# A change to a kernel

A Trainium2 kernel in raw Bass. Each change is traced through the code before it is run; then its result is given, and at the end why.

## The inputs

From the reference program:

~~~python
kernel_name = 'mk_adaln_ffn_d1_seqx_r4_30d875'
~~~

The reference program's inputs, by name, type and shape:

~~~text
x: float32 [2, 1024, 256]
cond_1024: float32 [2, 256]
L0_cond_weight: float32 [256, 256]
L0_ffn_router_w: float32 [8, 256]
L0_ffn_router_b: float32 [8]
L0_ffn_lang_w: float32 [4, 256]
L0_ffn_lang_b: float32 [4]
L0_ffn_w1: float32 [8, 256, 1024]
L0_ffn_b1: float32 [8, 1024]
L0_ffn_w2: float32 [8, 1024, 256]
L0_ffn_b2: float32 [8, 256]
~~~

## The kernel

This version passes the check below. Parts that the changes do not touch are left out, as marked.

~~~python
from contextlib import ExitStack
import concourse.bass as bass
from concourse import mybir
F32, F16 = mybir.dt.float32, mybir.dt.float16
F8 = mybir.dt.float8e4
BF16 = mybir.dt.bfloat16
I16, I32, U32 = mybir.dt.int16, mybir.dt.int32, mybir.dt.uint32
ALU, ACT, AX = mybir.AluOpType, mybir.ActivationFunctionType, mybir.AxisListType
ON_PE, ON_DVE = mybir.EngineType.PE, mybir.EngineType.DVE
RED = bass.bass_isa.ReduceOp
P = 128
NB, SEQ, D = 2, 1024, 256
E, L, F = 8, 4, 1024
NR = E + L
N = NB * SEQ
T = N // P
TB = T // NB
K = 2
NT = N * K // P + E - 1
KD, KF = D // P, F // P
GH = KF // 2
ROW = D + E
ROW16 = 2 * ROW
EPS = 1e-8
HALF = KD * F
SLOTS = 4
RING = 3
ROWS = 5
# ... lines 29 to 35 stand in the diff
GROUPS = 5
NH = 2 * RING
BIG = 1e30
FIELD_SCALE = 268 - 64
FIELD_GELU = 27
FIELD_MAX = 254
ULP = float(1 << 23)
ROUND = 1.5 * ULP
FIELD_H = 389 - 127
FIELD_HB = 267
FIELD_O = 113 + 64
C_GELU, C_H, C_O, C_P, NCUR = KF, KF + 1, KF + 2, KF + 3, KF + 4
def adaln_moe(nc, x, cond, cw, rw, rb, lw, lb, w1, b1, w2, b2, out):
# ... lines 49 to 54 left out
    with ctx:
        def sb(name, shape, dt=F32):
            return ctx.enter_context(nc.sbuf_tensor(name, shape, dt))
        def sem(name):
            return ctx.enter_context(nc.semaphore(name))
        wsp = sb("wsp", [P, E, 4 * HALF], F16)
        stage = sb("stage", [P, 4, HALF])
        pay = sb("pay", [P, T * ROW])
        onehot = sb("onehot", [P, K * T * P], F16)
        b2bc = sb("b2bc", [P, E, D])
        junk = sb("junk", [P, 4 * D], F8)
        rows = sb("rows", [P, ROWS, ROW])
        scratch = wsp[:, E - 2, :].bitcast(F32)
        xin_flat = wsp[:, E - 1, :].bitcast(F32)
        xin = xin_flat.rearrange("p (t d) -> p t d", t=T)
        at = [0]
        def carve(n):
            at[0] += n
            assert at[0] <= 2 * HALF
            return scratch[:, at[0] - n:at[0]]
        W = carve(KD * D).rearrange("p (k d) -> p k d", k=KD)
        WT = carve(KD * D).rearrange("p (o i) -> p o i", o=KD)
        Wsq = carve(KD * D).rearrange("p (k d) -> p k d", k=KD)
        Wyr = carve(NB * KD * WIDTH_Y).rearrange("p (b k n) -> p b k n", b=NB, k=KD)
# ... lines 79 to 86 stand in the diff
        iota = wsp[:, 4, 0:P * K * T].bitcast(I16).rearrange("p (s c) -> p s c", c=K * T)
        tilehot = wsp[:, 4, P * K * T:(P + NT) * K * T].rearrange("p (n c) -> p n c", c=K * T)
        first = sb("first", [P, E], I32)
        home = sb("home", [P, E], I32)
        tok1 = sb("tok1", [P, K * T], I32)
        tok16 = sb("tok16", [P, K * T], F16)
        padi = sb("padi", [P, 1], I32)
        padf = sb("padf", [P, 1])
        te = sb("te", [1, NT], I32)
# ... lines 96 to 99 left out
        biasr = sb("biasr", [P, NR])
        R = sb("R", [P, KD, NR])
# ... lines 102 to 104 left out
        b1r = rows[0:E * KF, 2, 0:P]
        tab = sb("tab", [P, E, NCUR])
        cur = sb("cur", [P, RING, NCUR])
# ... lines 108 to 111 left out
        gjunk = sb("gjunk", [P, 2, P], F8)
        ysum = sb("ysum", [P, T // 4])
        ysm = sb("ysm", [P, 1])
        ymax = sb("ymax", [P, 1])
# ... lines 116 to 122 stand in the diff
        yg = sb("yg", [P, 2])
        s1 = sb("s1", [P, 8, T])
        M16 = sb("M16", [P, T, E], F16)
        Mt = sb("Mt", [P, E], F16)
        tl = sb("tl", [P, 4, L + E])
        base = sb("base", [P, 3, E])
        tli = sb("tli", [P, 2, E], I32)
        tef = sb("tef", [1, NT - E])
# ... lines 131 to 162 stand in the diff
        w_in = [sem(f"w_in{i}") for i in range(max(PLACE) + 1)]
        b2_in = sem("b2_in"); pads_out = sem("pads_out"); x_copied = sem("x_copied"); y_written = sem("y_written")
        p_written = sem("p_written")
# ... lines 166 to 172 stand in the diff
        lang_in = sem("lang_in"); lang_exp = sem("lang_exp"); gap_in = sem("gap_in"); gap_exp = sem("gap_exp")
        picked = sem("picked"); p_ready = sem("p_ready"); counted = sem("counted"); ranked = sem("ranked")
        tile_hot = sem("tile_hot"); hot_ready = sem("hot_ready"); mapped = sem("mapped"); idx_ready = sem("idx_ready")
        te_ready = sem("te_ready")
        gram_done = sem("gram_done"); w_sq = sem("w_sq"); w_psum = sem("w_psum"); w_scaled = sem("w_scaled"); w_t = sem("w_t")
        w_high = sem("w_high"); w_split = sem("w_split")
        tab_ready = sem("tab_ready"); field_h = sem("field_h"); field_o = sem("field_o")
        dve_step = sem("dve_step"); cur_ready = sem("cur_ready")
# ... lines 181 to 187 stand in the diff
            if n % 2 == 0:
                return [wsp[:, e, s * HALF:(s + 1) * HALF].rearrange("p (c d) -> p c d", d=D) for s in range(2)]
            both = wsp[:, e, 2 * HALF:4 * HALF].rearrange("p (c s d) -> p c s d", c=KF, s=2)
            return [both[:, :, s, :] for s in range(2)]
# ... lines 192 to 222 left out
        def _(sp):
            sp.dma_start(condr[:, :], cond.rearrange("b (k p) -> (b k) p", p=P)).then_inc(cond_in, 16)
            sp.dma_start(W, cw.rearrange("(k p) d -> p k d", p=P)).then_inc(cw_in, 16)
            sp.dma_start(RL[0:E, :], rw).then_inc(rl_in, 16)
            sp.dma_start(RL[E:NR, :], lw).then_inc(rl_in, 16)
            for c in range(4):
                sp.dma_start(xin[:, 4 * c:4 * c + 4, :], x_tiles[:, 4 * c:4 * c + 4, :]).then_inc(x_in[c], 16)
            def load_weights(n):
                if earlier(n):
                    wait_split(sp, earlier(n)[-1])
                src = (w1_v if n % 2 == 0 else w2_v)[n // 2]
                dst = staged(n).rearrange("p (k a) d -> p k (a d)", k=KD if n % 2 == 0 else KF)
                sp.dma_start(dst, src).then_inc(w_in[PLACE[n]], 16)
            for n in range(4):
                load_weights(n)
            sp.wait_ge(xt_psum, T // 2)
# ... lines 239 to 244 stand in the diff
            for c in range(4):
                sp.wait_ge(y_split, 4 * c + 4)
                sp.dma_start(y_tiles[:, 4 * c:4 * c + 4, 0:D], payv[:, 4 * c:4 * c + 4, 0:D]).then_inc(y_written, 16)
            load_weights(6)
            load_weights(7)
            load_weights(8)
# ... lines 251 to 261 stand in the diff
        def _(pool):
            g = nc.gpsimd
            g.memset(warm[:, :], 0.0).then_inc(warm_ready, 1)
            g.memset(ones[:, :], 1.0).then_inc(ones_ready, 1)
            g.memset(ident[:, :], 0.0).then_inc(ident_set, 1)
            pool.wait_ge(ident_set, 1)
            g.affine_select(out=ident[:, :], in_=ident[:, :], compare_op=ALU.not_equal, fill=1.0, base=0,
                            pattern=[[-1, P]], channel_multiplier=1).then_inc(ident_ready, 1)
            g.memset(tri[:, :], 1.0).then_inc(consts, 1)
            g.memset(ones32[:, :], 1.0).then_inc(consts, 1)
            g.iota(first[:, :], pattern=[[-1, E]], base=E, channel_multiplier=0).then_inc(consts, 1)
            g.iota(home[:, :], pattern=[[P, E]], base=0, channel_multiplier=0).then_inc(consts, 1)
            g.iota(tok1[:, :], pattern=[[0, K], [P, T]], base=1, channel_multiplier=1).then_inc(consts, 1)
            g.iota(padi[:, :], pattern=[[0, 1]], base=N + 1, channel_multiplier=1).then_inc(consts, 1)
            g.iota(tiles_i[:, :, :], pattern=[[1, NT - E], [0, E]], base=0, channel_multiplier=0).then_inc(consts, 1)
            g.iota(te[:, 0:E], pattern=[[1, E]], base=0, channel_multiplier=0).then_inc(consts, 1)
            g.memset(lpp[:, :, L:L + 1], 0.0).then_inc(consts, 1)
            g.memset(tl[:, :, 0:L], 0.0).then_inc(consts, 1)
            g.memset(rows[:, 0, :], 0.0).then_inc(zero_ready, 1)
            pool.wait_ge(consts, 10)
            g.affine_select(out=tri[:, :], in_=tri[:, :], compare_op=ALU.is_gt, fill=0.0, base=0,
# ... lines 283 to 293 stand in the diff
                                     ).then_inc(gathered[j % ROWS], 16)
            pool.wait_ge(y_written, 16 * 4)
            pool.wait_ge(p_written, 16)
            pool.wait_ge(pads_out, 32)
            pool.wait_ge(idx_ready, 1)
            for j in range(ROWS):
                gather(j)
            for j in range(NT):
                if j + ROWS < NT:
# ... lines 303 to 307 left out
                pool.wait_ge(o_ready, j + 1)
                if j:
                    pool.wait_ge(added, 16 * j)
                g.indirect_dma_start(out=out, out_offset=bass.IndirectOffsetOnAxis(ap=idx[:, j:j + 1], axis=0),
                                     in_=outb[:, j % RING, :], in_offset=None,
                                     compute_op=ALU.add).then_inc(added, 16)
            pool.wait_ge(added, 16 * NT)
        @block.tensor
        def _(pe):
            mm, tr = nc.tensor.matmul, nc.tensor.transpose
            def keep_warm(n, bank, width):
# ... lines 319 to 329 stand in the diff
                    last = tr(ps[:, 0, (o * KD + k) * P:(o * KD + k + 1) * P], W[:, k, o * P:(o + 1) * P], ident[:, :])
            last.then_inc(wt_psum, 1)
            pe.wait_ge(sq_ready, 1)
            for o in range(KD):
                for k in range(KD):
                    last = mm(ps[:, 2, o * NB:(o + 1) * NB], Wsq[:, k, o * P:(o + 1) * P], ysq[:, k, :],
                              start=(k == 0), stop=(k == KD - 1))
            last.then_inc(v_psum, 1)
            def transpose_x(q):
                if q % 2 == 0:
                    pe.wait_ge(x_in[q // 2], 16)
                if q >= 2:
                    pe.wait_ge(xt_ready, q - 1)
                for t in range(2):
                    for k in range(KD):
# ... lines 345 to 358 stand in the diff
                    last = mm(ps[:, 3, b * D + o * P:b * D + (o + 1) * P],
                              dcol[:, o, b:b + 1].broadcast_to([P, P]), ident[:, :], start=True, stop=True)
            last.then_inc(d_psum, 1)
            pe.wait_ge(rd_ready, 1)
            pe.wait_ge(wt_ready, 1)
            for k in range(KD):
                for o in range(KD):
# ... lines 366 to 377 stand in the diff
                last.then_inc(y_psum, 1)
            def gram(g):
# ... lines 380 to 386 stand in the diff
                    at = n % 2 * P
                    for c in range(HALF // P):
                        cols = half[:, c * P:(c + 1) * P, 1]
                        last = mm(ps[:, gram_bank(g), at:at + P], cols, cols, start=(c == 0), stop=(c == HALF // P - 1))
                last.then_inc(gram_done, 1)
            def sum_squares(g):
                pe.wait_ge(w_sq, 2 * g + 2)
                mm(ps[:, gram_bank(g), WS:WS + 2], ones32[:, :], wsum[:, 2 * g:2 * g + 2], start=True,
                   stop=True).then_inc(w_psum, 1)
            pe.wait_ge(consts, 10)
            pe.wait_ge(consts2, 3)
# ... lines 398 to 419 stand in the diff
            mm(ps[:, 2, 0:T * E], tri[:, :], M16[:, :, :].rearrange("p t e -> p (t e)"), start=True, stop=False)
            for t in range(T - 1):
                last = mm(ps[:, 2, (t + 1) * E:T * E].rearrange("p (a e) -> p a e", e=E), ones[:, :],
                          M16[:, t:t + 1, :].broadcast_to([P, T - 1 - t, E]), start=False, stop=(t == T - 2))
            last.then_inc(ranked, 1)
            gram(3)
            sum_squares(3)
            pe.wait_ge(hot_ready, 1)
            for c in range(K * T):
                last = mm(ps[:, MB, 0:NT], ohv[:, :, c], tilehot[:, :, c], start=(c == 0), stop=(c == K * T - 1))
            last.then_inc(mapped, 1)
            gram(4)
# ... lines 432 to 447 stand in the diff
                steps = [(0, 0, 0), (0, 0, 1), (0, 1, 0), (0, 1, 1), (1, 0, 0), (1, 1, 0)]
                for q, (w, k, part) in enumerate(steps):
# ... lines 450 to 465 stand in the diff
                    j, g = up
                    if j < E:
                        wait_split(pe, 2 * j)
                    if g == 0:
                        pe.wait_ge(x_split, j + 1)
                if down is not None:
# ... lines 472 to 474 left out
                    pe.wait_ge(h_split, 2 * j + g + 1)
# ... lines 476 to 482 left out
                if down is not None and down[1] == 1:
                    down_last.then_inc(l2_done, 1)
# ... lines 485 to 500 left out
        def _(act):
            a = nc.scalar
            act.dma_start(b1r[:, :], b1.rearrange("e (c p) -> (e c) p", p=P)).then_inc(b1_in, 16)
            act.dma_start(biasr[:, 0:E], rb.rearrange("(a n) -> a n", a=1).broadcast_to([P, E])).then_inc(bias_in, 16)
            act.dma_start(biasr[:, E:NR], lb.rearrange("(a n) -> a n", a=1).broadcast_to([P, L])).then_inc(bias_in, 16)
            act.wait_ge(warm_ready, 1)
            a.activation(warm[:, :], warm[:, :], ACT.Sqrt)
            act.wait_ge(wt_psum, 1)
# ... lines 509 to 524 stand in the diff
                    act.wait_ge(gram_done, g + 1)
                    if n >= 2:
                        act.wait_ge(w_sq, n - 1)
                    at = n % 2 * P
                    a.activation(gjunk[:, n % 2, :], ps[:, gram_bank(g), at:at + P], ACT.Relu,
# ... lines 530 to 536 stand in the diff
                act.wait_ge(w_scaled, n // 2 + 1)
                a.activation(parts_of(n)[0], staged(n), ACT.Copy, scale=wscale[:, n:n + 1]).then_inc(w_high, 1)
# ... lines 539 to 558 stand in the diff
            gram_sums(4)
# ... lines 560 to 567 stand in the diff
                             scale=cur[:, j % RING, C_H:C_H + 1]).then_inc(h_high1 if g else h_high0, 1)
            def gelus(j, g):
                if g == 0:
                    act.wait_ge(cur_ready, j + 1)
                act.wait_ge(l1_done, 2 * j + g + 1)
                if j:
                    act.wait_ge(h_split, 2 * j + g - 1)
                for c in range(GH):
                    cc = g * GH + c
                    last = a.activation(h32[:, g, c * P:(c + 1) * P], ps[:, HB + (2 * j + g) % RING, c * P:(c + 1) * P],
                                        ACT.Gelu, bias=cur[:, j % RING, cc:cc + 1],
                                        scale=cur[:, j % RING, C_GELU:C_GELU + 1])
                last.then_inc(gelu_done, 1)
                if g == 0 or j < EARLY:
                    high_h(j, g)
            def weigh(j):
                r = j % RING
                act.wait_ge(o_read, j + 1)
                a.activation(outb[:, r, :], outb[:, r, :], ACT.Copy, scale=cur[:, r, C_P:NCUR]).then_inc(o_ready, 1)
# ... lines 587 to 606 left out
        def _(dve):
            v = nc.vector
            steps = [0]
            def step(ins):
                steps[0] += 1
                ins.then_inc(dve_step, 1)
                dve.wait_ge(dve_step, steps[0])
# ... lines 614 to 618 left out
            dve.wait_ge(cond_psum, 1)
            step(v.tensor_scalar(ys[:, :, :], ps[:, 7, 0:NB * KD].rearrange("p (b k) -> p k b", b=NB), D ** -0.5, None,
                                 ALU.mult))
            v.tensor_tensor(ysq[:, :, :], ys[:, :, :], ys[:, :, :], ALU.mult).then_inc(sq_ready, 1)
            dve.wait_ge(v_psum, 1)
            v.tensor_scalar(dv[:, 0, :], ps[:, 2, 0:KD * NB], EPS, None, ALU.add).then_inc(v_ready, 1)
# ... lines 625 to 632 left out
            v.tensor_tensor(dcol[:, :, :].rearrange("p o b -> p (o b)"), dv[:, 2, :], dv[:, 3, :],
                            ALU.mult).then_inc(d_ready, 1)
            dve.wait_ge(d_ready, 1)
            for b in range(NB):
                last = v.tensor_tensor(Rd[:, :, b, :], R[:, :, :], dcol[:, :, b:b + 1].broadcast_to([P, KD, NR]), ALU.mult)
            last.then_inc(rd_ready, 1)
            dve.wait_ge(d_psum, 1)
            for b in range(NB):
                for k in range(KD):
                    v.scalar_tensor_tensor(out=Wyr[:, b, k, 0:D], in0=W[:, k, :], scalar=ys[:, k, b:b + 1],
                                           in1=ps[:, 3, b * D:(b + 1) * D], op0=ALU.mult, op1=ALU.mult)
            dve.wait_ge(wr_psum, 1)
            wr = ps[:, 4, 0:KD * NB * NR].rearrange("p (k b n) -> p b k n", k=KD, b=NB)
            for b in range(NB):
                last = v.tensor_tensor(Wyr[:, b, :, D:], wr[:, b, :, :], ys[:, :, b:b + 1].broadcast_to([P, KD, NR]), ALU.mult)
            last.then_inc(wyr_ready, 1)
# ... lines 649 to 657 stand in the diff
            step(v.tensor_scalar(yg[:, 1:2], yt[:, :], -1.0, float(FIELD_H), ALU.mult, ALU.add))
            def scale_weights(g):
                n = 2 * g
                dve.wait_ge(w_psum, g + 1)
                step(v.tensor_scalar(wround[:, n:n + 2], ps[:, gram_bank(g), WS:WS + 2].bitcast(I32), 2.0 ** -24, ROUND,
                                     ALU.mult, ALU.add))
                v.tensor_scalar(wscale[:, n:n + 2].bitcast(I32), wround[:, n:n + 2], -ULP,
                                (FIELD_SCALE + 1 + ROUND) * ULP, ALU.mult, ALU.add).then_inc(w_scaled, 1)
                v.tensor_scalar(wt[:, n:n + 2], wround[:, n:n + 2], -(ROUND + 1), 1.0, ALU.add, ALU.mult).then_inc(w_t, 1)
            def split_low(n):
                hi, lo = parts_of(n)
# ... lines 669 to 695 stand in the diff
            step(v.tensor_reduce(s1[:, 1, :], le[:, :, :], AX.X, ALU.add))
            step(v.reciprocal(s1[:, 2, :], s1[:, 1, :]))
            step(v.tensor_tensor(lpp[:, :, 0:L], le[:, :, :], over(s1[:, 2, :], L), ALU.mult))
            step(v.tensor_tensor(le[:, :, :], lpp[:, :, 0:L], lpp[:, :, 1:L + 1], ALU.add))
            for q in range(E // L):
                last = v.scalar_tensor_tensor(out=route[:, :, q * L:(q + 1) * L], in0=le[:, :, :], scalar=0.1,
                                              in1=route[:, :, q * L:(q + 1) * L], op0=ALU.mult, op1=ALU.add)
            step(last)
            def pick(k, logits, m):
                step(v.tensor_reduce(s1[:, m, :], logits, AX.X, ALU.max))
                step(v.tensor_tensor(eq[:, :, :], logits, over(s1[:, m, :], E), ALU.is_equal))
                step(v.tensor_tensor(eq[:, :, :], eq[:, :, :],
                                     first[:, :].rearrange("p (a e) -> p a e", a=1).broadcast_to([P, T, E]), ALU.mult))
# ... lines 709 to 714 stand in the diff
            step(v.tensor_tensor(M16[:, :, :], oh[:, 0, :, :], oh[:, 1, :, :], ALU.add))
            with nc.allow_low_precision(reason="counts of at most 16"):
                v.tensor_reduce(Mt[:, :], M16[:, :, :].rearrange("p t e -> p e t"), AX.X, ALU.add).then_inc(picked, 1)
            v.tensor_tensor(s1[:, 4, :], s1[:, 7, :], s1[:, 6, :], ALU.subtract).then_inc(gap_in, 1)
            scale_weights(1)
            scale_weights(2)
            dve.wait_ge(counted, 1)
            step(v.tensor_scalar(tli[:, 0, :], ps[:, 3, 0:E], float(P - 1), None, ALU.add))
            step(v.tensor_scalar(tli[:, 1, :], tli[:, 0, :], 7, None, ALU.logical_shift_right))
# ... lines 724 to 735 left out
            v.tensor_tensor(payv[:, :, D:ROW], eq[:, :, :], r2[:, :, :], ALU.add).then_inc(p_ready, 1)
# ... lines 737 to 753 left out
            def every(q, n):
                return slot[:, q:q + 1, :].broadcast_to([P, n, K * T])
            dve.wait_ge(iota_ready, 1)
            v.tensor_tensor(tilehot[:, :, :], iota[:, 0:NT, :], every(1, NT), ALU.is_equal).then_inc(tile_hot, 1)
            v.tensor_tensor(ohv[:, :, :], iota[:, :, :], every(2, P), ALU.is_equal)
            dve.wait_ge(tile_hot, 1)
            v.tensor_tensor(tilehot[:, :, :], tilehot[:, :, :], tok16[:, :].rearrange("p (a c) -> p a c", a=1).broadcast_to(
                [P, NT, K * T]), ALU.mult).then_inc(hot_ready, 1)
            scale_weights(3)
            step(v.tensor_tensor(cmp[:, :, :], tiles_i[:, :, :],
# ... lines 764 to 772 stand in the diff
                                   op0=ALU.add, op1=ALU.add).then_inc(idx_ready, 1)
            wt2 = wt[:, :].rearrange("p (e w) -> p e w", w=2)
            def tables(e0, e1):
                n = e0 - GROUPS + 2 if e0 else 1
                dve.wait_ge(w_t, e1)
                v.tensor_scalar(tab[:, e0:e1, C_GELU].bitcast(I32), wt2[:, e0:e1, 0], yg[:, 0:1], ULP, ALU.add, ALU.mult)
                v.scalar_tensor_tensor(out=fld[:, 0, e0:e1], in0=wt2[:, e0:e1, 0], scalar=yg[:, 1:2],
                                       in1=nfb[:, e0:e1], op0=ALU.subtract, op1=ALU.max).then_inc(field_h, 1)
                dve.wait_ge(field_h, n)
                v.tensor_scalar(tab[:, e0:e1, C_H].bitcast(I32), fld[:, 0, e0:e1], -ULP, None, ALU.mult)
                v.scalar_tensor_tensor(out=fld[:, 1, e0:e1], in0=wt2[:, e0:e1, 1], scalar=float(FIELD_O),
                                       in1=fld[:, 0, e0:e1], op0=ALU.add, op1=ALU.add).then_inc(field_o, 1)
                dve.wait_ge(field_o, n)
                v.tensor_scalar(tab[:, e0:e1, C_O].bitcast(I32), fld[:, 1, e0:e1], 1.0, ULP, ALU.max,
                                ALU.mult).then_inc(tab_ready, 1)
# ... lines 788 to 795 stand in the diff
                    dve.wait_ge(o_ready, j - RING + 1)
                if j < E:
                    dve.wait_ge(tab_ready, max(j - GROUPS + 2, 1))
                dve.wait_ge(t_done, j + 1)
                v.tensor_copy(cur[:, r, 0:C_P], tab[:, bass.ds(e, 1), 0:C_P].rearrange("p a c -> p (a c)"))
                v.tensor_copy(cur[:, r, C_P:NCUR], rows[:, j % ROWS, bass.ds(e + D, 1)]).then_inc(cur_ready, 1)
            def parts_of_h(j, g):
                return [hsp[:, (2 * j + g) % NH, part, :, :].rearrange("p c n -> p (c n)") for part in range(2)]
            def high_h(j):
                dve.wait_ge(gelu_done, 2 * j + 2)
                v.tensor_scalar(parts_of_h(j, 1)[0], h32[:, 1, :], cur[:, j % RING, C_H:C_H + 1], None,
                                ALU.mult).then_inc(h_high1, 1)
            def low_h(j, g):
                hi, lo = parts_of_h(j, g)
                dve.wait_ge(h_high1 if g else h_high0, j + 1)
                v.scalar_tensor_tensor(out=lo, in0=h32[:, g, :], scalar=cur[:, j % RING, C_H:C_H + 1], in1=hi,
                                       op0=ALU.mult, op1=ALU.subtract).then_inc(h_split, 1)
            def rows_out(j):
                r, e = j % RING, expert(j)
                if j == 0:
                    dve.wait_ge(b2_in, 16)
                dve.wait_ge(l2_done, j + 1)
                if j >= RING:
# ... lines 819 to 825 stand in the diff
            expert_table(0)
            expert_table(1)
            split_low(2)
# ... lines 829 to 831 left out
            for j in range(NT):
                if j >= EARLY:
# ... lines 834 to 868 left out
~~~

## The check

Each version is built for the chip and then run in the instruction-level simulator with its race detector on. The run must end, and the outputs must be finite and agree with the reference within bounds. A version can fail by a data race, a semaphore race, a deadlock, NaN or inf, wrong values, a read of memory that it has not written, or a refusal by the build. The simulator fills memory that was never written with NaN and refuses most reads of bytes that still belong to an earlier tile. The race detector takes semaphore waits and drains, with what follows from them, as order. Queue order serves between TensorE's matmuls and transposes, except in the row-tile case below; on another engine it does not order a compute instruction's write after an earlier compute instruction's read, whatever the distance. It also counts as data races, when nothing orders them, two engines on one PSUM bank and 32-partition quadrant, reads included; two matmuls from different row tiles of one tiling mode into one bank and quadrant; and two Pool instructions in which different Q7 cores both read or both write the same 16 partitions, the cores being counted from each operand's start partition. A wait on an engine's compute instruction covers its earlier compute instructions. Most reads of SBUF or PSUM bytes last written under another tensor's name are refused, padding included.

## Change 1, to the kernel above

~~~diff
--- before.py
+++ after.py
@@ -29,7 +29,7 @@
 WARM = 12
 PLACE = (0, 1, 2, 3, 4, 5, 6, 7, 8, 9, 0, 2, 4, 5, 1, 3)
 LOW_ORDER = (0, 2, 1, 4, 3, 6, 5, 8, 7, 10, 9, 12, 11, 14, 13, 15)
-BANKS_Y = 6
+BANKS_Y = 5
 WIDTH_Y = D + NR
 EARLY = 8
 BATCH = 8
@@ -79,8 +79,8 @@
         payv = pay[:, :].rearrange("p (t r) -> p t r", t=T)
         payh = pay[:, :].bitcast(F16).rearrange("p (t r) -> p t r", t=T)
         xT = payv[:, :, 0:D]
+        y_words = payh[:, :, 0:2 * D].rearrange("p t (n s) -> p t n s", s=2)
         ident = sb("ident", [P, P])
-        ident16 = sb("ident16", [P, P], F16)
         tri = sb("tri", [P, P], F16)
         ones = sb("ones", [P, P], F16)
         ones32 = sb("ones32", [P, P])
@@ -116,7 +116,7 @@
         yt = sb("yt", [P, 1], I32)
         yscale = sb("yscale", [P, 1])
         bmx = sb("bmx", [P, E])
-        bmax = sb("bmax", [P, E])
+        bm8 = sb("bm8", [E, 1])
         bfield = sb("bfield", [P, E], I32)
         fld = sb("fld", [P, 2, E])
         nfb = sb("nfb", [P, E])
@@ -131,32 +131,35 @@
         slot = sb("slot", [P, 3, K * T], I16)
         idx = sb("idx", [P, NT], U32)
         warm = sb("warm", [P, 1])
+        work = wsp[:, 4, (P + NT) * K * T:].bitcast(F32)
         route_at = [0]
         def share(*shape):
             n = 1
             for q in shape:
                 n *= q
             route_at[0] += n
-            assert route_at[0] <= E * D
-            flat = b2bc[:, :, :].rearrange("p e d -> p (e d)")[:, route_at[0] - n:route_at[0]]
+            assert route_at[0] <= 2 * HALF - (P + NT) * K * T // 2
+            flat = work[:, route_at[0] - n:route_at[0]]
             return flat.rearrange("p (t e) -> p t e", t=shape[0]) if len(shape) == 2 else flat.rearrange(
                 "p (k t e) -> p k t e", k=shape[0], t=shape[1])
         lg, lpp, le = share(T, NR), share(T, L + 1), share(T, L)
-        cmp, tiles_i = share(NT - E, E)[0:1], share(NT - E, E)[0:1].bitcast(I32)
+        tiles_i = share(NT - E, E)[0:1].bitcast(I32)
         padv = share(1, NT)[:, 0, :]
         eq, r2, oh = share(T, E), share(T, E), share(K, T, E)
         own = share(K, T, E)
+        cmp = own[0:1].rearrange("p k t e -> p (k t e)")[:, 0:(NT - E) * E].rearrange("p (n e) -> p n e", e=E)
         h32 = pay[:, 0:2 * GH * P].rearrange("p (g n) -> p g n", g=2)
         hsp = pay[:, 2 * GH * P:2 * GH * P + NH * GH * P].bitcast(F16).rearrange(
             "p (h s c n) -> p h s c n", h=NH, s=2, c=GH)
         ohv = onehot[:, :].rearrange("p (s c) -> p s c", s=P)
-        xsp = onehot[:, 0:RING * 2 * D].rearrange("p (r s k n) -> p r s k n", r=RING, s=2, k=KD)
+        xwords = onehot[:, 0:RING * 2 * D].bitcast(F32).rearrange("p (r n) -> p r n", r=RING)
+        xsp = onehot[:, 0:RING * 2 * D].rearrange("p (r k n s) -> p r k n s", r=RING, k=KD, s=2)
         outb = onehot[:, RING * 2 * D:RING * 4 * D].bitcast(F32).rearrange("p (r n) -> p r n", r=RING)
         ps = ctx.enter_context(nc.psum_tensor("ps", [P, 8, 512], F32))
-        HB, OB, XB, MB = 0, 3, 6, 4
-        YMAX, YS, WS = 256, 384, 400
+        HB, OB, XB, MB, SB = 0, 3, 6, 4, 5
+        YMAX, YS, BM, BS, WS = 0, 128, 192, 384, 400
         ones_ready = sem("ones_ready"); ident_set = sem("ident_set"); ident_ready = sem("ident_ready")
-        ident16_ready = sem("ident16_ready"); warm_ready = sem("warm_ready"); zero_ready = sem("zero_ready")
+        warm_ready = sem("warm_ready"); zero_ready = sem("zero_ready")
         consts = sem("consts"); iota_ready = sem("iota_ready"); consts2 = sem("consts2")
         cond_in = sem("cond_in"); cw_in = sem("cw_in"); rl_in = sem("rl_in"); b1_in = sem("b1_in"); bias_in = sem("bias_in")
         x_in = [sem(f"x_in{c}") for c in range(4)]
@@ -166,7 +169,7 @@
         cond_psum = sem("cond_psum"); wt_psum = sem("wt_psum"); wt_ready = sem("wt_ready"); rl_psum = sem("rl_psum")
         sq_ready = sem("sq_ready"); v_psum = sem("v_psum"); v_ready = sem("v_ready"); v_root = sem("v_root")
         d_ready = sem("d_ready"); rd_ready = sem("rd_ready"); d_psum = sem("d_psum"); wr_psum = sem("wr_psum")
-        wyr_ready = sem("wyr_ready"); b1_psum = sem("b1_psum"); b1_ready = sem("b1_ready"); b1_max = sem("b1_max")
+        wyr_ready = sem("wyr_ready"); b1_psum = sem("b1_psum"); b1_ready = sem("b1_ready"); b1_max = sem("b1_max"); bm_psum = sem("bm_psum"); bs_psum = sem("bs_psum"); nfb_ready = sem("nfb_ready")
         xt_psum = sem("xt_psum"); xt_ready = sem("xt_ready"); x_sq = sem("x_sq"); ym_ready = sem("ym_ready")
         ym_psum = sem("ym_psum"); y_max = sem("y_max"); ys_psum = sem("ys_psum"); ys_ready = sem("ys_ready")
         y_psum = sem("y_psum"); y_high = sem("y_high"); y_split = sem("y_split"); lg_read = sem("lg_read")
@@ -181,7 +184,7 @@
         gathered = [sem(f"gathered{r}") for r in range(ROWS)]
         t_done = sem("t_done"); x_split = sem("x_split")
         l1_done = sem("l1_done"); gelu_done = sem("gelu_done"); h_high0 = sem("h_high0"); h_high1 = sem("h_high1")
-        h_split = sem("h_split"); l2_done = sem("l2_done"); o_read = sem("o_read"); o_ready = sem("o_ready")
+        h_split = sem("h_split"); l2_done = sem("l2_done"); o_sum = sem("o_sum"); o_read = sem("o_read"); o_ready = sem("o_ready")
         added = sem("added")
         def parts_of(n):
             e = n // 2
@@ -239,6 +242,8 @@
             sp.wait_ge(x_sq, 4)
             load_weights(4)
             load_weights(5)
+            sp.dma_start(b2bc[:, :, :].rearrange("p e d -> p (e d)"),
+                         b2.rearrange("(a e) d -> a (e d)", a=1).broadcast_to([P, E * D])).then_inc(b2_in, 16)
             sp.wait_ge(zero_ready, 1)
             sp.dma_start(y_rows[N:N + P, :], rows[:, 0, :]).then_inc(pads_out, 16)
             sp.dma_start(out[N:N + P, :], rows[:, 0, 0:D]).then_inc(pads_out, 16)
@@ -251,11 +256,10 @@
             load_weights(9)
             sp.wait_ge(p_ready, 1)
             sp.dma_start(y_tiles[:, :, D:ROW], payv[:, :, D:ROW]).then_inc(p_written, 16)
+            for j in range(RING):
+                sp.wait_ge(gathered[j], 16)
             for b in range(NB):
                 sp.dma_start(out[b * SEQ:(b + 1) * SEQ, :], x[b]).then_inc(x_copied, 16)
-            sp.wait_ge(idx_ready, 1)
-            sp.dma_start(b2bc[:, :, :].rearrange("p e d -> p (e d)"),
-                         b2.rearrange("(a e) d -> a (e d)", a=1).broadcast_to([P, E * D])).then_inc(b2_in, 16)
             for n in (10, 11, 14, 12, 15, 13):
                 load_weights(n)
         @block.gpsimd
@@ -283,11 +287,8 @@
                             pattern=[[1, P]], channel_multiplier=-1).then_inc(consts2, 1)
             g.tensor_copy(padf[:, :], padi[:, :]).then_inc(consts2, 1)
             g.tensor_copy(tok16[:, :], tok1[:, :]).then_inc(consts2, 1)
-            pool.wait_ge(ident_ready, 1)
-            g.tensor_copy(ident16[:, :], ident[:, :]).then_inc(ident16_ready, 1)
+            pool.wait_ge(wyr_ready, 1)
             g.iota(iota[:, :, :], pattern=[[1, P], [0, K * T]], base=0, channel_multiplier=0).then_inc(iota_ready, 1)
-            pool.wait_ge(b1_ready, 1)
-            g.partition_all_reduce(bmax[:, :], bmx[:, :], P, RED.max).then_inc(b1_max, 1)
             def gather(j):
                 g.indirect_dma_start(out=rows[:, j % ROWS, :], out_offset=None, in_=y_rows,
                                      in_offset=bass.IndirectOffsetOnAxis(ap=idx[:, j:j + 1], axis=0)
@@ -319,11 +320,11 @@
                 for _ in range(n):
                     mm(ps[:, bank, 512 - width:512], ones[:, :], ones[:, 0:1].broadcast_to([P, width]), start=True, stop=True)
             pe.wait_ge(ones_ready, 1)
-            keep_warm(6, 5, 256)
+            keep_warm(8, 5, 256)
             pe.wait_ge(ident_ready, 1)
             pe.wait_ge(cond_in, 16)
             tr(ps[:, 7, 0:NB * KD], condr[:, :], ident[0:NB * KD, 0:NB * KD]).then_inc(cond_psum, 1)
-            keep_warm(4, 5, 256)
+            keep_warm(5, 5, 256)
             pe.wait_ge(cw_in, 16)
             for o in range(KD):
                 for k in range(KD):
@@ -345,14 +346,16 @@
                         last = tr(ps[:, 6 + q % 2, (t * KD + k) * P:(t * KD + k + 1) * P],
                                   xin[:, 2 * q + t, k * P:(k + 1) * P], ident[:, :])
                 last.then_inc(xt_psum, 1)
+            pe.wait_ge(cond_psum, 1)
+            pe.wait_ge(sq_ready, 1)
+            transpose_x(0)
+            transpose_x(1)
             pe.wait_ge(rl_in, 32)
             for k in range(KD):
                 last = tr(ps[:, 1, k * NR:(k + 1) * NR], RL[:, k * P:(k + 1) * P], ident[0:NR, 0:NR])
             last.then_inc(rl_psum, 1)
-            pe.wait_ge(cond_psum, 1)
-            pe.wait_ge(sq_ready, 1)
-            transpose_x(0)
-            transpose_x(1)
+            transpose_x(2)
+            transpose_x(3)
             pe.wait_ge(d_ready, 1)
             for b in range(NB):
                 for o in range(KD):
@@ -366,12 +369,11 @@
                     last = mm(ps[:, 4, k * NB * NR:(k + 1) * NB * NR], WT[:, o, k * P:(k + 1) * P],
                               Rd[:, o, :, :].rearrange("p b n -> p (b n)"), start=(o == 0), stop=(o == KD - 1))
             last.then_inc(wr_psum, 1)
-            for q in range(2, T // 2):
-                transpose_x(q)
+            transpose_x(4)
             def rows_of_y(t):
                 pe.wait_ge(xt_ready, t // 2 + 1)
                 if t >= BANKS_Y:
-                    pe.wait_ge(lg_read, (t - BANKS_Y) // 2 + 1)
+                    pe.wait_ge(lg_read, t - BANKS_Y + 1)
                 for k in range(KD):
                     last = mm(ps[:, t % BANKS_Y, 0:WIDTH_Y], xT[:, t, k * P:(k + 1) * P], Wyr[:, t // TB, k, :],
                               start=(k == 0), stop=(k == KD - 1))
@@ -380,7 +382,7 @@
                 if g >= 2:
                     pe.wait_ge(w_scaled, g - 1)
                 if g == 1:
-                    pe.wait_ge(lg_read, BANKS_Y)
+                    pe.wait_ge(nfb_ready, 1)
                 for n in (2 * g, 2 * g + 1):
                     pe.wait_ge(w_in[PLACE[n]], 16 * (len(earlier(n)) + 1))
                     half = staged_flat(n).bitcast(BF16).rearrange("p (a two) -> p a two", two=2)
@@ -398,22 +400,30 @@
             pe.wait_ge(wyr_ready, 1)
             for t in range(T):
                 rows_of_y(t)
-                if t == 5:
+                if t in (1, 3, 5):
+                    transpose_x(5 + t // 2)
+                if t == 2:
                     pe.wait_ge(ym_ready, 1)
-                    tr(ps[0:1, XB, YMAX:YMAX + P], ysm[:, :], ident[:, :]).then_inc(ym_psum, 1)
+                    tr(ps[0:1, SB, YMAX:YMAX + P], ysm[:, :], ident[:, :]).then_inc(ym_psum, 1)
+                if t == 3:
                     pe.wait_ge(y_max, 1)
-                    mm(ps[:, XB, YS:YS + 1], ones32[0:1, :], ymax[0:1, :], start=True, stop=True).then_inc(ys_psum, 1)
-                if t == 7:
+                    mm(ps[:, SB, YS:YS + 1], ones32[0:1, :], ymax[0:1, :], start=True, stop=True).then_inc(ys_psum, 1)
+                if t == 6:
                     pe.wait_ge(b1_in, 16)
                     pe.wait_ge(ys_ready, 1)
-                    tr(ps[:, XB, 0:E * KF], b1r[:, :], ident[0:E * KF, 0:E * KF]).then_inc(b1_psum, 1)
+                    tr(ps[:, SB, BM:BM + E * KF], b1r[:, :], ident[0:E * KF, 0:E * KF]).then_inc(b1_psum, 1)
                 if t == 9:
-                    gram(0)
-                if t == 13:
-                    sum_squares(0)
+                    pe.wait_ge(b1_ready, 1)
+                    tr(ps[0:E, SB, 256:256 + P], bmx[:, :], ident[:, :]).then_inc(bm_psum, 1)
+                if t == 12:
+                    pe.wait_ge(b1_max, 1)
+                    mm(ps[:, SB, BS:BS + E], bm8[:, 0:1].broadcast_to([E, P]), ident[0:E, 0:E], start=True,
+                       stop=True).then_inc(bs_psum, 1)
+            gram(0)
             gram(1)
+            sum_squares(0)
+            sum_squares(1)
             gram(2)
-            sum_squares(1)
             sum_squares(2)
             pe.wait_ge(picked, 1)
             mm(ps[:, 3, 0:E], ones[:, :], Mt[:, :], start=True, stop=True).then_inc(counted, 1)
@@ -432,16 +442,13 @@
             sum_squares(4)
             for _ in range(WARM):
                 mm(ps[:, 2, :], ones[:, :], onehot[:, 0:512], start=True, stop=True)
-            pe.wait_ge(ident16_ready, 1)
             expert = lookup(ON_PE)
             def transpose_rows(j):
                 pe.wait_ge(gathered[j % ROWS], 16 * (j // ROWS + 1))
                 if j:
                     pe.wait_ge(x_split, j)
-                halves = rows[:, j % ROWS, 0:D].bitcast(F16)
-                tp = ps[:, XB, 0:D].bitcast(F16)
-                for q in range(2 * KD):
-                    last = tr(tp[:, q * P:(q + 1) * P], halves[:, q * P:(q + 1) * P], ident16[:, :])
+                for k in range(KD):
+                    last = tr(ps[:, XB, k * P:(k + 1) * P], rows[:, j % ROWS, k * P:(k + 1) * P], ident[:, :])
                 last.then_inc(t_done, 1)
             def up_step(j, g, c):
                 e = expert(j)
@@ -450,16 +457,20 @@
                     o = w * HALF + k * F + (g * GH + c) * P
                     last = mm(ps[:, HB + (2 * j + g) % RING, c * P:(c + 1) * P],
                               wsp[:, bass.ds(e, 1), o:o + P].rearrange("p a f -> p (a f)"),
-                              xsp[:, j % RING, part, k, :], start=(q == 0), stop=(q == len(steps) - 1))
+                              xsp[:, j % RING, k, :, 1 - part], start=(q == 0), stop=(q == len(steps) - 1))
                 return last
             def down_step(j, g, c):
                 e = expert(j)
                 cc = g * GH + c
-                for q, (part, w) in enumerate(((0, 0), (0, 1), (1, 0))):
-                    o = 2 * HALF + (cc * 2 + w) * D
-                    last = mm(ps[:, OB + j % 2, 0:D], hsp[:, (2 * j + g) % NH, part, c, :],
-                              wsp[:, bass.ds(e, 1), o:o + D].rearrange("p a f -> p (a f)"),
-                              start=(cc == 0 and q == 0), stop=(cc == KF - 1 and q == 2))
+                o = 2 * HALF + cc * 2 * D
+                if j < EARLY:
+                    steps = ((0, 0, D), (0, D, D), (1, 0, D))
+                else:
+                    steps = ((0, 0, 2 * D), (1, 0, D))
+                for q, (part, w, width) in enumerate(steps):
+                    last = mm(ps[:, OB + j % 2, 0:width], hsp[:, (2 * j + g) % NH, part, c, :],
+                              wsp[:, bass.ds(e, 1), o + w:o + w + width].rearrange("p a f -> p (a f)"),
+                              start=(cc == 0 and q == 0), stop=(cc == KF - 1 and q == len(steps) - 1))
                 return last
             def blocks(up, down):
                 if up is not None:
@@ -509,16 +520,24 @@
             a.activation(WT.rearrange("p o i -> p (o i)"), ps[:, 0, :], ACT.Copy).then_inc(wt_ready, 1)
             act.wait_ge(v_ready, 1)
             a.activation(dv[:, 1, :], dv[:, 0, :], ACT.Sqrt).then_inc(v_root, 1)
-            for q in range(T // 2):
+            def copy_xt(q):
                 act.wait_ge(xt_psum, q + 1)
                 a.activation(xT[:, 2 * q:2 * q + 2, :], ps[:, 6 + q % 2, :].rearrange("p (t n) -> p t n", t=2),
                              ACT.Copy).then_inc(xt_ready, 1)
-            for c in range(4):
+            def square_x(c):
                 act.wait_ge(x_in[c], 16)
                 if c:
                     act.wait_ge(x_sq, c)
                 a.activation(junk[:, :].rearrange("p (t d) -> p t d", t=4), xin[:, 4 * c:4 * c + 4, :], ACT.Square,
                              accum_out=ysum[:, c:c + 1], saturate=False).then_inc(x_sq, 1)
+            copy_xt(0)
+            copy_xt(1)
+            square_x(0)
+            copy_xt(2)
+            copy_xt(3)
+            for c in range(1, 4):
+                square_x(c)
+            copy_xt(4)
             a.activation(warm[:, :], dv[:, 0, 0:1], ACT.Exp)
             def gram_sums(g):
                 for n in (2 * g, 2 * g + 1):
@@ -530,7 +549,7 @@
                                  accum_out=wsum[:, n:n + 1], saturate=False).then_inc(w_sq, 1)
             def split_high(n):
                 if n in (8, 9):
-                    act.wait_ge(mapped, 1)
+                    act.wait_ge(idx_ready, 1)
                 if n >= 10:
                     wait_split(act, {10: 6, 11: 7, 12: 8, 13: 9, 14: 12, 15: 13}[n])
                 act.wait_ge(w_in[PLACE[n]], 16 * (len(earlier(n)) + 1))
@@ -539,20 +558,20 @@
             act.wait_ge(ys_ready, 1)
             for t in range(T):
                 act.wait_ge(y_psum, t + 1)
-                a.activation(payh[:, t, 0:D], ps[:, t % BANKS_Y, 0:D], ACT.Copy, scale=yscale[:, 0:1]).then_inc(y_high, 1)
-                if t == 11:
-                    gram_sums(0)
+                a.activation(y_words[:, t, :, 1], ps[:, t % BANKS_Y, 0:D], ACT.Copy, scale=yscale[:, 0:1]).then_inc(y_high, 1)
+                if t in (0, 2, 4):
+                    copy_xt(5 + t // 2)
             act.wait_ge(lang_in, 1)
             a.activation(le[:, :, :], lpp[:, :, 0:L], ACT.Exp).then_inc(lang_exp, 1)
+            gram_sums(0)
             gram_sums(1)
             split_high(0)
             gram_sums(2)
-            split_high(1)
             act.wait_ge(gap_in, 1)
             a.activation(s1[:, 5, :], s1[:, 4, :], ACT.Exp).then_inc(gap_exp, 1)
             a.activation(warm[:, :], s1[:, 4, 0:1], ACT.Gelu)
-            split_high(2)
-            split_high(3)
+            for n in range(1, 4):
+                split_high(n)
             gram_sums(3)
             for n in range(4, 8):
                 split_high(n)
@@ -560,8 +579,7 @@
             split_high(8)
             def copy_x(j):
                 act.wait_ge(t_done, j + 1)
-                a.activation(xsp[:, j % RING, :, :, :].rearrange("p s k n -> p (s k n)"),
-                             ps[:, XB, 0:D].bitcast(F16), ACT.Copy).then_inc(x_split, 1)
+                a.activation(xwords[:, j % RING, :], ps[:, XB, 0:D], ACT.Copy).then_inc(x_split, 1)
             def high_h(j, g):
                 act.wait_ge(gelu_done, 2 * j + g + 1)
                 a.activation(hsp[:, (2 * j + g) % NH, 0, :, :].rearrange("p c n -> p (c n)"), h32[:, g, :], ACT.Copy,
@@ -649,9 +667,9 @@
             dve.wait_ge(x_sq, 4)
             v.tensor_reduce(ysm[:, :], ysum[:, :], AX.X, ALU.max).then_inc(ym_ready, 1)
             dve.wait_ge(ym_psum, 1)
-            v.tensor_reduce(ymax[0:1, :], ps[0:1, XB, YMAX:YMAX + P], AX.X, ALU.max).then_inc(y_max, 1)
+            v.tensor_reduce(ymax[0:1, :], ps[0:1, SB, YMAX:YMAX + P], AX.X, ALU.max).then_inc(y_max, 1)
             dve.wait_ge(ys_psum, 1)
-            step(v.tensor_scalar(yt[:, :], ps[:, XB, YS:YS + 1].bitcast(I32), 24, None, ALU.logical_shift_right))
+            step(v.tensor_scalar(yt[:, :], ps[:, SB, YS:YS + 1].bitcast(I32), 24, None, ALU.logical_shift_right))
             v.tensor_scalar(yscale[:, :].bitcast(I32), yt[:, :], -ULP, FIELD_SCALE * ULP, ALU.mult,
                             ALU.add).then_inc(ys_ready, 1)
             v.tensor_scalar(yg[:, 0:1], yt[:, :], -float(FIELD_GELU), None, ALU.add)
@@ -669,27 +687,32 @@
                 dve.wait_ge(w_high, n + 1)
                 v.scalar_tensor_tensor(out=lo, in0=staged(n), scalar=wscale[:, n:n + 1], in1=hi,
                                        op0=ALU.mult, op1=ALU.subtract).then_inc(w_split, 1)
-            dve.wait_ge(bias_in, 32)
-            for i in range(T // 2):
-                for t in (2 * i, 2 * i + 1):
-                    dve.wait_ge(y_high, t + 1)
-                    v.scalar_tensor_tensor(out=payh[:, t, D:2 * D], in0=ps[:, t % BANKS_Y, 0:D], scalar=yscale[:, 0:1],
-                                           in1=payh[:, t, 0:D], op0=ALU.mult, op1=ALU.subtract).then_inc(y_split, 1)
-                b = 2 * i % BANKS_Y
-                v.tensor_tensor(lg[:, 2 * i:2 * i + 2, :], ps[:, b:b + 2, D:WIDTH_Y],
-                                biasr[:, :].rearrange("p (a n) -> p a n", a=1).broadcast_to([P, 2, NR]),
-                                ALU.add).then_inc(lg_read, 1)
-                if i == 4:
+            def scale_of_b1(t):
+                if t == 7:
                     dve.wait_ge(b1_psum, 1)
-                    step(v.tensor_copy(tab[:, :, 0:KF], ps[:, XB, 0:E * KF].rearrange("p (e c) -> p e c", e=E)))
+                    step(v.tensor_copy(tab[:, :, 0:KF], ps[:, SB, BM:BM + E * KF].rearrange("p (e c) -> p e c", e=E)))
                     v.tensor_reduce(bmx[:, :], tab[:, :, 0:KF], AX.X, ALU.max,
                                     apply_absolute_value=True).then_inc(b1_ready, 1)
-                if i == 6:
-                    scale_weights(0)
+                if t == 10:
+                    dve.wait_ge(bm_psum, 1)
+                    v.tensor_reduce(bm8[:, :], ps[0:E, SB, 256:256 + P], AX.X, ALU.max).then_inc(b1_max, 1)
+                if t == 13:
+                    dve.wait_ge(bs_psum, 1)
+                    step(v.tensor_scalar(bfield[:, :], ps[:, SB, BS:BS + E].bitcast(I32), 23, None,
+                                         ALU.logical_shift_right))
+                    v.tensor_scalar(nfb[:, :], bfield[:, :], -float(FIELD_HB), -float(FIELD_MAX), ALU.add,
+                                    ALU.max).then_inc(nfb_ready, 1)
+            dve.wait_ge(bias_in, 32)
+            for t in range(T):
+                dve.wait_ge(y_high, t + 1)
+                v.scalar_tensor_tensor(out=y_words[:, t, :, 0], in0=ps[:, t % BANKS_Y, 0:D], scalar=yscale[:, 0:1],
+                                       in1=y_words[:, t, :, 1], op0=ALU.mult, op1=ALU.subtract).then_inc(y_split, 1)
+                v.tensor_tensor(lg[:, t, :], ps[:, t % BANKS_Y, D:WIDTH_Y], biasr[:, :], ALU.add).then_inc(lg_read, 1)
+                scale_of_b1(t)
             lang, route = lg[:, :, E:NR], lg[:, :, 0:E]
             def over(ap, n):
                 return ap.rearrange("p (t a) -> p t a", a=1).broadcast_to([P, T, n])
-            dve.wait_ge(lg_read, T // 2)
+            dve.wait_ge(lg_read, T)
             step(v.tensor_reduce(s1[:, 0, :], lang, AX.X, ALU.max))
             v.tensor_tensor(lpp[:, :, 0:L], lang, over(s1[:, 0, :], L), ALU.subtract).then_inc(lang_in, 1)
             dve.wait_ge(lang_exp, 1)
@@ -709,6 +732,7 @@
                 step(v.tensor_reduce(s1[:, 3, :], eq[:, :, :], AX.X, ALU.max))
                 step(v.tensor_tensor(oh[:, k, :, :], eq[:, :, :], over(s1[:, 3, :], E), ALU.is_equal))
             pick(0, route, 6)
+            scale_weights(0)
             step(v.scalar_tensor_tensor(out=r2[:, :, :], in0=oh[:, 0, :, :], scalar=-BIG, in1=route,
                                         op0=ALU.mult, op1=ALU.add))
             pick(1, r2[:, :, :], 7)
@@ -764,9 +788,7 @@
                                  tl[0:1, 3:4, L:].broadcast_to([1, NT - E, E]), ALU.is_ge))
             step(v.tensor_reduce(tef[:, :], cmp[:, :, :], AX.X, ALU.add))
             v.tensor_scalar(te[:, E:NT], tef[:, :], float(E - 1), None, ALU.min).then_inc(te_ready, 1)
-            dve.wait_ge(b1_max, 1)
-            step(v.tensor_scalar(bfield[:, :], bmax[:, :].bitcast(I32), 23, None, ALU.logical_shift_right))
-            step(v.tensor_scalar(nfb[:, :], bfield[:, :], -float(FIELD_HB), -float(FIELD_MAX), ALU.add, ALU.max))
+            dve.wait_ge(nfb_ready, 1)
             dve.wait_ge(mapped, 1)
             step(v.tensor_scalar(padv[:, :], ps[:, MB, 0:NT], 0.0, padf[:, 0:1], ALU.is_equal, ALU.mult))
             v.scalar_tensor_tensor(out=idx[:, :], in0=ps[:, MB, 0:NT], scalar=-1.0, in1=padv[:, :],
@@ -788,8 +810,7 @@
             expert = lookup(ON_DVE)
             def copy_x(j):
                 dve.wait_ge(t_done, j + 1)
-                v.tensor_copy(xsp[:, j % RING, :, :, :].rearrange("p s k n -> p (s k n)"),
-                              ps[:, XB, 0:D].bitcast(F16)).then_inc(x_split, 1)
+                v.tensor_copy(xwords[:, j % RING, :], ps[:, XB, 0:D]).then_inc(x_split, 1)
             def expert_table(j):
                 r, e = j % RING, expert(j)
                 if j >= RING:
@@ -819,7 +840,11 @@
                     dve.wait_ge(added, 16 * (j - RING + 1))
                 v.scalar_tensor_tensor(out=outb[:, r, :], in0=ps[:, OB + j % 2, 0:D], scalar=cur[:, r, C_O:C_O + 1],
                                        in1=b2bc[:, bass.ds(e, 1), :].rearrange("p a d -> p (a d)"),
-                                       op0=ALU.mult, op1=ALU.add).then_inc(o_read, 1)
+                                       op0=ALU.mult, op1=ALU.add).then_inc(o_read if j < EARLY else o_sum, 1)
+                if j >= EARLY:
+                    dve.wait_ge(o_sum, j - EARLY + 1)
+                    v.scalar_tensor_tensor(out=outb[:, r, :], in0=ps[:, OB + j % 2, D:2 * D], scalar=cur[:, r, C_O:C_O + 1],
+                                           in1=outb[:, r, :], op0=ALU.mult, op1=ALU.add).then_inc(o_read, 1)
             split_low(0)
             scale_weights(4)
             tables(0, GROUPS)
~~~

### Trace

1. Hunks in order.
- `BANKS_Y` 6 to 5: y tiles use banks 0-4.
- `y_words` views `payh` as (n, s); `ident16` goes; `bmax` becomes `bm8` [E,1].
- `share` carves from `work`, the tail of `wsp[:, 4]`, not `b2bc`; `cmp` aliases `own[0:1]`.
- `xwords`, new `xsp` order; `SB` = 5; YMAX 0, YS 128, BM 192, BS 384; new semaphores `bm_psum`, `bs_psum`, `nfb_ready`, `o_sum`.
- SP: `b2bc` load moves up without `idx_ready`; x copies follow `gathered[0..2]`.
- Pool: `iota` follows `wyr_ready`; `partition_all_reduce` goes.
- PE: more warm-ups in bank 5; `transpose_x` spread out; `lg_read` per tile; `gram(1)` on `nfb_ready`; small transposes and matmuls in bank 5; fp32 `transpose_rows`; stepped `xsp`; wide `down_step`.
- ACT: `copy_xt`, `square_x` reordered; `split_high(8, 9)` on `idx_ready`; `gram_sums(0)` later.
- DVE: `scale_of_b1`, per-tile `lg`, `scale_weights(0)` moved, second add in `rows_out`.

2. Space of `work`. HALF = 2048, K*T = 32, NT = 23. The limit is 4096 − 151·16 = 1680 words. Shares: 192+80+64+120+23+128+128+256+256 = 1247. It fits. The start is element 4832 of F16, byte 9664, a multiple of 4. `cmp` takes 120 of the 256 words of `own`. The last readers of `own` lie in lines left out; the printed `step` chains are on the same engine.

3. Does `split_high(8)` overwrite `wsp[:, 4]` too early? It waits on `idx_ready`, set by the DVE op that reads `padv`, after `dve.wait_ge(mapped, 1)`. So PE's read of `tilehot` and all earlier DVE uses of `work` are covered. ACT's `le` Exp is followed by `dve.wait_ge(lang_exp, 1)`. Pool's `tiles_i` iota and `lpp` memset are under `consts`. Where weights are staged (`staged`) is left out.

4. SP. Do the x copies on `gathered[j] >= 16` form a cycle? Gathers need `y_written`, `p_written`, `pads_out` and `idx_ready`, all issued before this point on SP or produced on DVE from `mapped`. PE's `gram(3)` needs weights 6 and 7, loaded earlier. No cycle. Can the wait be met by two increments? `gathered[0]` gets its second 16 from `gather(5)`, issued in the loop at j = 0. The scatter's wait on `x_copied` lies in lines 303-307, left out, so whether `gather(5)` precedes it is not visible. Its increments carry the value past 16 and the first gather has completed by then, as slot 0 is reused only after its readers.

5. Early `sp.wait_ge(xt_psum, T // 2)` then `x_sq`, then `load_weights(4)`. `xt_psum` reaches 8 at `transpose_x(7)`, at t = 5 of the y loop. PE needs `consts`, `wyr_ready`, `xt_ready`, none of which depends on SP's later work. `y_split` waits come later. Closed.

6. PE/ACT chain for deadlock. `transpose_x(2)` waits `xt_ready >= 1`; `copy_xt(0)` follows `v_root` on ACT. The R copy on `rl_psum` is in lines left out; `rl_psum` precedes `transpose_x(2)` on PE. `transpose_x(3)` needs `copy_xt(1)`. `transpose_x(4)` needs `copy_xt(2)`. ACT then runs `copy_xt(4)` and stops at `ys_ready`. PE: t = 0 needs `xt_ready` 1; t = 1, `transpose_x(5)` needs 4; t = 2 needs `ym_ready`; t = 3, `transpose_x(6)` needs 5, given by `copy_xt(4)`; then `y_max`, `ys_psum`. DVE gives `ys_ready`. t = 5 waits `lg_read >= 1`, then `transpose_x(7)` needs 6 from `copy_xt(5)` at ACT t = 0. ACT t = 2 needs `xt_psum` 7, t = 4 needs 8, which follows `rows_of_y(5)`, which needs only tile 0. t = 15 waits `lg_read >= 11` and `xt_ready` 8. Every wait is reachable.

7. Does `y_words[:, t]` overwrite `xT[:, t]` early? ACT waits `y_psum >= t + 1`, so the matmuls reading it are done. Bank t % 5: ACT reads, DVE reads after `y_high`, PE rewrites after `lg_read >= t − 4`, the count of tile t − 5. Ordered. First use: bank 0 after `wt_ready`, banks 2-4 after `wyr_ready`.

8. Bank 5. Warm-ups write columns 256-511, PE to PE in queue order. YMAX write, DVE read on `ym_psum`, YS write on `y_max`, read on `ys_psum`. BM write waits `ys_ready`, which covers the `yt` read. BM spans 192-255. DVE copies it at t = 7 (`b1_psum` comes at PE t = 6), `b1_ready` gates the t = 9 transpose into 256-383, `bm_psum` gates the reduce, `b1_max` gates the BS matmul, `bs_psum` the shift. PE t = 9 needs DVE tile 7, which needs PE tile 7 only. PE t = 12 needs DVE tile 10. The BS matmul has 8 rows while neighbours have 128; all start at partition 0, one row tile. It gives `bm8[e]` on every partition, exact through the identity. Ordered throughout.

9. `gram(0)` now follows the loop with no wait of its own besides `w_in`. Which bank? `gram_bank` is left out. In the old code `gram(0)` ran at t = 9 with banks 0-5 busy and XB = 6 read at i == 4, and `gram(1)` waited for `lg_read >= 6`, tiles 0-11, whose banks 4 and 5 were then final. The new wait on `nfb_ready` marks the end of bank 5 reads, so `gram(1)` fits bank 5 and `gram(0)` bank 7 or 6. Banks 6 and 7 were last read by `copy_xt(6)` and `copy_xt(7)`, covered by `xt_ready >= 8` in `rows_of_y(14)`. `gram(2)` waits `w_scaled >= 1`, after `sum_squares(0)` and `scale_weights(0)`, which follows `lg_read >= T`. No cycle: `gram_sums(0, 1)` follow `lang_exp` on ACT.

10. `scale_weights(0)` now sits after `pick(0)`; its neighbour reads `oh`, stepped in `pick`. `wround` columns are distinct. `nfb` is read after `dve.wait_ge(nfb_ready, 1)`. `ps[:, 3]` and `ps[:, 2]` writes follow `picked`, after all `lg` reads. `ps[:, MB]` follows `hot_ready`.

11. Packed words. Slot 1 (upper half) holds the high fp16, slot 0 the low. `xsp[..., 1 - part]` picks slot 1 for part 0. Consistent. The packed word passes a fp32 transpose and an fp32 Copy on ACT or DVE. Its fp32 exponent is five fp16 exponent bits plus three mantissa bits; all ones needs an fp16 inf or NaN, which the scaling avoids. A subnormal pattern needs a high part below 2^-17, where a flush loses little. The Trainium skill, "PSUM — Partial Sum Buffer", says transposes write the input dtype uncast. Padded rows are zero. Writes to PSUM are 4-byte.

12. `down_step` for j ≥ 8: width 512, one bank. cc = 0, q = 0 starts the group over 0-511; q = 1 adds into 0-255. Columns 256-511 hold hi × lo weights, as `both` is laid out (c, s, d). `rows_out` adds them after `o_sum >= j − 7`: j = 8 gives 1, j = 22 gives 15. `o_read` still counts one per tile. PE's reuse wait on the bank is `pe.wait_ge(h_split, 2 * j + g + 1)`, and the order of `rows_out` and `low_h` in DVE's loop, which it rests on, is left out; `o_read` now fires on the last reader.

13. Weighing. No fault shows in the printed lines. The riskiest new access is `gram(0)` into its unseen bank, closed by `pe.wait_ge(xt_ready, t // 2 + 1)` for banks 6 and 7. Lesser risks are the packed words and SP's wait on `gathered`. The forecast is a pass.

Verdict before the run: it passes the check (chance of passing: 66 in 100).

### Result

The version passed the check. It also gave the right result on a Trainium2 chip.

## Why change 1 passed

A near version failed with a data race:

~~~text
PsumBankConflict: PSUM bank conflict (core 0): DVE READ(ps) and the earlier PE WRITE(ps) both use PSUM bank 6, partitions 0-31, and nothing orders them: the earlier instruction is PE instruction #69 and engine DVE is only synchronized with PE instructions through #63.
Prior Instruction I-612 :  PE Matmult out=[dt.float32@ps_set+3456:[[4096, 128], [1, 128]]] in=[dt.float32@ident_set:[[128, 128], [1, 128]], dt.float32@wsp_set+32128:[[32768, 128], [1, 128]]] start_tensor_calc=True stop_tensor_calc=True is_transpose=True tile_size=(128, 128) tile_position=(0, 0)  update:S[xt_psum]++1
[cut]
~~~

From that version to this one:

~~~diff
--- before.py
+++ after.py
@@ -668,7 +668,7 @@
             v.tensor_reduce(ysm[:, :], ysum[:, :], AX.X, ALU.max).then_inc(ym_ready, 1)
             dve.wait_ge(ym_psum, 1)
-            v.tensor_reduce(ymax[0:1, :], ps[0:1, XB, YMAX:YMAX + P], AX.X, ALU.max).then_inc(y_max, 1)
+            v.tensor_reduce(ymax[0:1, :], ps[0:1, SB, YMAX:YMAX + P], AX.X, ALU.max).then_inc(y_max, 1)
             dve.wait_ge(ys_psum, 1)
-            step(v.tensor_scalar(yt[:, :], ps[:, XB, YS:YS + 1].bitcast(I32), 24, None, ALU.logical_shift_right))
+            step(v.tensor_scalar(yt[:, :], ps[:, SB, YS:YS + 1].bitcast(I32), 24, None, ALU.logical_shift_right))
             v.tensor_scalar(yscale[:, :].bitcast(I32), yt[:, :], -ULP, FIELD_SCALE * ULP, ALU.mult,
                             ALU.add).then_inc(ys_ready, 1)
~~~

The change moves the small scale computations out of bank `XB` (6) into a new bank `SB` (5), and every writer and reader must move together. Bank 6 is no longer idle at that time: `transpose_x(q)` writes `ps[:, 6 + q % 2, ...]`, and the y loop now issues `transpose_x(5 + t // 2)` at t = 1, 3, 5, so `transpose_x(6)` writes bank 6 at t = 3.

In the near version DVE still read `ps[0:1, XB, YMAX:YMAX + P]` after `dve.wait_ge(ym_psum, 1)`. That increment comes at t = 2 and covers only earlier PE instructions. The message shows a transpose from `wsp` carrying `xt_psum`, PE #69, with DVE synchronized through #63. The gap of 6 fits two matmuls of `rows_of_y(3)` and four transposes. The input offset 32128 is tile 13, k = 1 of `xin` (28672 + 13·256 + 128), which, of PE's transposes, only `transpose_x(6)` reads. The `yt` read waits for `ys_psum`, which PE issues after `transpose_x(6)`, so the pair is that reduce and `transpose_x(6)`. The rule is in the message and in the Trainium skill, "PSUM — Partial Sum Buffer": two engines unordered on one bank and quadrant collide. The read would also have taken x data instead of the maxima (not run past the conflict).

With `ps[0:1, SB, ...]` and `ps[:, SB, YS:YS + 1]`, bank 5 alternates strictly through `ym_psum`, `y_max`, `ys_psum` and `ys_ready`. In the original kernel the `XB` reads were safe because all eight `transpose_x` calls preceded the y loop.

The trace in hindsight. Step 8 decided it, tracing each write and read of bank 5 to its semaphore. Step 13 ranked `gram(0)` as riskiest, whereas the near version broke on the reads that step 8 closed. Steps 2 and 12 count with a wrong `NT`: `N * K // P + E - 1` is 32 + 7 = 39, not 23. The limit in step 2 is therefore 4096 − 167·16 = 1424 words, the shares sum to 1391, `work` starts at element 5344 (byte 10688, a multiple of 4) and `cmp` takes 248 of the 256 words of `own`; it still fits, with 33 words to spare rather than 433. In step 12 the last tile is j = 38, which waits for `o_sum >= 31`; the wait is correct for every j. Step 9 inferred `gram_bank` from the old waits; steps 2, 3, 4, 6 and 12 rested on left-out lines (readers of `own`, `staged`, slot reuse of `rows`, the R copy, bank reuse). The pass settles those orderings for the race detector, SP's wait on `gathered` included, and the chip run settles step 11's packed words for these inputs.

To carry over. When a change moves PSUM scratch results to another bank while rescheduling other PE writes, check that every reader names the new bank, and list which writes now land in the old bank after the semaphore that reader waits on.
